# A change to a kernel

A Trainium2 kernel in raw Bass for eight cores. Each change is traced through the code before it is run; then its result is given, and at the end why.

## The inputs

From the reference program:

~~~python
kernel_name = 'mk_recurrent_d1_jaxref_2048_8c30a0'
def setup_inputs(seed: int = 0):
    np.random.seed(seed)
    _w = jnp.asarray
    def _L0_attn_setup():
        import jax, jax.numpy as jnp
        import numpy as np
        B, S, H, D = (2, 4096, 16, 128)
        HID = H * D
        C = 128
        EPS = 1e-06
        key = jax.random.key(seed)
        ks = jax.random.split(key, 9)
        sc = 0.02
        w = lambda k: jax.random.normal(k, (HID, HID), jnp.float32) * sc
        return {'x': jax.random.normal(ks[0], (B, S, HID), jnp.float32), 'Wq': w(ks[1]), 'bq': jnp.zeros((HID,), jnp.float32), 'Wk': w(ks[2]), 'bk': jnp.zeros((HID,), jnp.float32), 'Wv': w(ks[3]), 'bv': jnp.zeros((HID,), jnp.float32), 'Wo': w(ks[4]), 'bo': jnp.zeros((HID,), jnp.float32)}
    _L0_attn_in = _L0_attn_setup()
    def _L0_ffn_setup():
        import jax, jax.numpy as jnp
        import numpy as np
        EPS = 1e-05
        key = jax.random.key(seed)
        k1, k2 = jax.random.split(key)
        B, S, D_IN, D_OUT = (8, 2048, 2048, 2048)
        x = jax.random.normal(k1, (B, S, D_IN), dtype=jnp.float32)
        W = jax.random.normal(k2, (D_IN, D_OUT), dtype=jnp.float32)
        ln_w = jnp.ones((D_IN,), dtype=jnp.float32)
        ln_b = jnp.zeros((D_IN,), dtype=jnp.float32)
        return {'x': x, 'W': W, 'ln_w': ln_w, 'ln_b': ln_b}
    _L0_ffn_in = _L0_ffn_setup()
    _d = {
        "L0_attn_x": _L0_attn_in["x"],
        "L0_attn_Wq": _L0_attn_in["Wq"],
        "L0_attn_bq": _L0_attn_in["bq"],
        "L0_attn_Wk": _L0_attn_in["Wk"],
        "L0_attn_bk": _L0_attn_in["bk"],
        "L0_attn_Wv": _L0_attn_in["Wv"],
        "L0_attn_bv": _L0_attn_in["bv"],
        "L0_attn_Wo": _L0_attn_in["Wo"],
        "L0_attn_bo": _L0_attn_in["bo"],
        "L0_ffn_W": _L0_ffn_in["W"],
        "L0_ffn_ln_w": _L0_ffn_in["ln_w"],
        "L0_ffn_ln_b": _L0_ffn_in["ln_b"],
    }
    _x0 = _d["L0_attn_x"]
    _d["L0_attn_x"] = jax.random.normal(jax.random.fold_in(jax.random.key(seed), 1), (8, 4096, 2048), dtype=_x0.dtype)
    del _x0
    return _d
~~~

## The kernel

This version passes the check below. Parts that the changes do not touch are left out, as marked.

~~~python
import numpy as np
import ml_dtypes
from contextlib import ExitStack
import concourse.bass as bass
import concourse.mybir as mybir
from concourse.bass_utils import run_bass_kernel_spmd
F32 = mybir.dt.float32
BF16 = mybir.dt.bfloat16
AF = mybir.ActivationFunctionType
ALU = mybir.AluOpType
AX = mybir.AxisListType.X
S = 4096
D = 2048
H = 16
T = 1024
NP = S // T
NT = D // 128
MT = T // 128
EPS_LN = 1e-5
EPS_AT = 1e-6
N_CORES = 8
NG = 160
QK0 = 32
FO0 = 96
NCHUNK = 20
LAST_SLOT = 68
SCALE_SLOT = 20
def tern_slot(b):
    return 22 + (19 * b) // 4
TERN_AT = {tern_slot(b): b for b in range(16)}
B_AT = {tern_slot(4 * n + 3) + 3: n for n in range(4)}
def abs_step(a):
    return 17 + 2 * a if a < 7 else QK0 + 2 * (a - 7) + 1
ABS_AT = {abs_step(a): a for a in range(16)}
def ln_step(p, m):
    if p == 0:
        return FO0 + 16 * (2 + m // 4) + 1 + 4 * (m % 4)
    return FO0 + 16 * (m // 2) + 8 + 4 * (m % 2)
LN_AT = [{ln_step(p, m): (p + 1) * MT + m for m in range(MT)} if p + 1 < NP else {}
         for p in range(NP)]
def of_fo(i):
    n, m = divmod(i - FO0, 16)
    return n, m % 8, m >= 8
def turn_of_banks():
    turn = []
    for g in range(NP * NG):
        turn.append(("g", g))
        t = g - QK0
        if t == SCALE_SLOT:
            turn.append(("scale", 0))
        if t in B_AT:
            turn.append(("b", B_AT[t]))
    return turn
TURN = turn_of_banks()
PLACE = {what: k for k, what in enumerate(TURN)}
def unit(p, h, s):
    return (p * H + h) * 2 + s
def slot_units(t):
    hh, r = divmod(t, 4)
    def head(h, s):
        return (h, s) if 0 <= h < H else None
    if r == 0:
        return head(hh - 2, 1), head(hh - 1, 0), None
    if r == 1:
        return None, None, head(hh - 1, 0)
    if r == 2:
        return head(hh - 1, 0), head(hh - 1, 1), None
    return None, None, head(hh - 1, 1)
def build_nc():
    nc = bass.Bass("TRN2", target_bir_lowering=False, dynamic_dma_scratch_size=8192)
    x_in = nc.dram_tensor("x", [S, D], F32, kind="ExternalInput")
    y_out = nc.dram_tensor("y", [S, D], F32, kind="ExternalOutput")
    wv_in = nc.dram_tensor("w_v", [4, 128, 8192], F32, kind="ExternalInput")
    wqk_in = nc.dram_tensor("w_qk", [8, 128, 8192], F32, kind="ExternalInput")
    wo_in = nc.dram_tensor("w_o", [4, 128, 8192], F32, kind="ExternalInput")
    wf_in = nc.dram_tensor("w_f", [4, 128, 8192], F32, kind="ExternalInput")
    bq_in = nc.dram_tensor("b_q", [128, NT], F32, kind="ExternalInput")
    bk_in = nc.dram_tensor("b_k", [128, NT], F32, kind="ExternalInput")
    bv_in = nc.dram_tensor("b_v", [1, D], F32, kind="ExternalInput")
    bo_in = nc.dram_tensor("b_o", [1, D], F32, kind="ExternalInput")
    lnw_in = nc.dram_tensor("lnw", [128, NT], F32, kind="ExternalInput")
    lnb_in = nc.dram_tensor("lnb", [128, NT], F32, kind="ExternalInput")
    identb_in = nc.dram_tensor("identb", [128, 128], BF16, kind="ExternalInput")
    maskb_in = nc.dram_tensor("maskb", [128, 128], BF16, kind="ExternalInput")
    wscf = nc.dram_tensor("wscf", [4, 128, 8192], BF16, kind="Internal")
    with ExitStack() as ctx:
        e_ = ctx.enter_context
        def sb(name, shape, dt, cx=None):
            return (cx or ctx).enter_context(nc.sbuf_tensor(name, shape, dt))
# ... lines 90 to 101 left out
        lnw = sb("lnw_s", [128, NT], F32)
        lnb = sb("lnb_s", [128, NT], F32)
# ... lines 104 to 112 left out
        thr = sb("thr", [128, 2], F32)
# ... lines 114 to 116 left out
        with ExitStack() as cx:
# ... lines 118 to 123 left out
                am = [sb(f"am{i}", [128, 512], BF16, cy) for i in range(2)]
                cum = sb("cum", [128, 512], F32, cy)
                prod = sb("prod", [128, 512], BF16, cy)
                rz = sb("rz", [128, 512], F32, cy)
                ch = sb("ch", [128, 384], F32, cy)
                kvb = [sb(f"kvb{i}", [128, 512], BF16, cy) for i in range(2)]
            with ExitStack() as cy:
                xln = [sb(f"xln{i}", [128, D], F32, cy) for i in range(2)]
                xn = [sb(f"xn{i}", [128, D], BF16, cy) for i in range(2)]
                big = [sb(f"big{i}", [128, NT * T], BF16, cy) for i in range(2)]
                with ExitStack() as cz:
                    stg = [sb(f"stg{i}", [128, D], F32, cz) for i in range(2)]
                    tern = [sb(f"tern{i}", [128, D], BF16, cz) for i in range(4)]
                with ExitStack() as cz:
                    wpr = [sb(f"wpr{i}", [128, 2 * D], BF16, cz) for i in range(2)]
                big.append(sb("big2", [128, NT * T], BF16, cy))
                xfirst = xln + stg
        pj = [e_(nc.psum_tensor(f"pj{i}", [128, 512], F32)) for i in range(4)]
        px = [e_(nc.psum_tensor(f"px{i}", [128, 512], F32)) for i in range(2)]
        pa = e_(nc.psum_tensor("pa", [128, 512], F32))
        po = e_(nc.psum_tensor("po", [128, 512], F32))
        pxt = [t.ap().bitcast(BF16) for t in px]
        ptr = pxt + [t.ap().bitcast(BF16) for t in (pa, po)]
        def sem(name):
            return e_(nc.semaphore(name))
        s_id = sem("id")
        s_ini = sem("ini")
        s_w = [[sem(f"w{i}_{j}") for j in range(4)] for i in range(3)]
        s_x = [sem(f"x{i}") for i in range(4)]
        s_xt = [sem(f"xt{i}") for i in range(2)]
        s_xr = [sem(f"xr{i}") for i in range(4)]
        s_ys = [sem(f"ys{i}") for i in range(4)]
        s_br = [sem(f"br{i}") for i in range(2)]
        s_stg = [sem(f"stg{i}") for i in range(2)]
        s_wst = [sem(f"wst{i}") for i in range(2)]
        s_mm = sem("mm")
        s_scl = sem("scl")
        s_tr = sem("tr")
        s_bmm = sem("bmm")
        s_kt = sem("kt")
        s_a = sem("a")
# ... lines 165 to 170 left out
        s_abs = sem("abs")
        s_wp = sem("wp")
# ... lines 173 to 179 left out
        s_pseq = sem("pseq")
        s_acc = sem("acc")
        s_vseq = sem("vseq")
# ... lines 183 to 197 left out
        s_xn = sem("xn")
        s_ter = sem("ter")
        s_wsum = sem("wsum")
        s_thr = sem("thr")
        INI_ALL = 5 * 16
        def xbuf(p):
            return big[(2 * p) % 3]
        def vbuf(p):
            return big[(2 * p + 1) % 3]
        def blocks(ap):
            return ap.rearrange("p (j c) -> p j c", c=128)
        block = e_(nc.Block())
        @block.sync
        def _(sync):
            def load_first(m):
                if m >= 4:
                    sync.wait_ge(s_xn, m - 3)
                sync.dma_start(out=xfirst[m % 4][:, :],
                               in_=x_in[m * 128:(m + 1) * 128, :]
                               ).then_inc(s_x[m % 4], 16)
            def load_x(g):
                if g % MT == 0:
                    sync.wait_ge(s_nrm, g // MT * 32)
                sync.wait_ge(s_xn, g - 1)
                sync.dma_start(out=xln[g % 2][:, :],
                               in_=x_in[g * 128:(g + 1) * 128, :]
                               ).then_inc(s_x[g % 2], 16)
            def transpose_x(g):
                p, m = divmod(g, MT)
                if g == MT:
                    sync.wait_ge(s_wst[0], 8 * 16)
                    sync.wait_ge(s_wst[1], 8 * 16)
                    sync.wait_ge(s_acc, 16)
                if m == 0 and p > 1:
                    sync.wait_ge(s_mm, (p - 1) * NG)
                sync.wait_ge(s_xn, g + 1)
                sync.dma_start_transpose(
                    out=xbuf(p)[:, :].rearrange(
                        "p (i t) -> p i t", t=T)[:, :, m * 128:(m + 1) * 128],
                    in_=xn[g % 2][:, :]).then_inc(s_xt[g % 2], 16)
            def load_bias(p, e):
                k = p * 8 + e
                if 2 <= e < 6:
                    sync.wait_ge(s_vev, p * 32 + (e - 1) * 8)
                elif e >= 6:
                    sync.wait_ge(s_oev, p * 32 + (e - 5) * 8)
                elif p > 0:
                    sync.wait_ge(s_oev, (p - 1) * 32 + (e + 3) * 8)
                src = (bv_in, bo_in)[e // 4]
                n = e % 4
                sync.dma_start(
                    out=brow[k % 2][:, :],
                    in_=src[0:1, n * 512:(n + 1) * 512].broadcast_to([128, 512])
                    ).then_inc(s_br[k % 2], 16)
            def load_piece(a, second):
                n, q = divmod(a, 4)
                k = a + 16 * second
                if second:
                    if a < 2:
                        sync.wait_ge(s_abs, 15 + a)
                    else:
                        sync.wait_ge(s_wst[a % 2], 16 * (a // 2))
                        sync.wait_ge(s_acc, a - 1)
                elif a >= 2:
                    sync.wait_ge(s_abs, a - 1)
                else:
                    sync.wait_ge(s_xn, MT)
                sync.dma_start(out=stg[k % 2][:, :],
                               in_=wf_in[n, :, q * D:(q + 1) * D]
                               ).then_inc(s_stg[k % 2], 16)
            def store_piece(b):
                n, q = divmod(b, 4)
                sync.wait_ge(s_wp, b + 1)
                sync.dma_start(out=wscf[n, :, q * D:(q + 1) * D],
                               in_=wpr[b % 2][:, 0:D]).then_inc(s_wst[b % 2], 16)
            def load_xr(p, n, m):
                k = (p * 4 + n) * 8 + m
                if k >= 4:
                    sync.wait_ge(s_ys[k % 4], 16 * (k // 4))
                g = p * MT + m
                sync.dma_start(out=xy[k % 4][:, :],
                               in_=x_in[g * 128:(g + 1) * 128, n * 512:(n + 1) * 512]
                               ).then_inc(s_xr[k % 4], 16)
            def ternary(i):
                t = i - QK0
                if i in ABS_AT and ABS_AT[i] >= 2:
                    load_piece(ABS_AT[i], 0)
                if i == 15:
                    sync.wait_ge(s_mm, 14)
                    load_piece(0, 0)
                    load_piece(1, 0)
                if t == SCALE_SLOT - 1:
                    load_piece(0, 1)
                    load_piece(1, 1)
                if t - 1 in TERN_AT:
                    store_piece(TERN_AT[t - 1])
                if t - 4 in TERN_AT and TERN_AT[t - 4] + 2 < 16:
                    load_piece(TERN_AT[t - 4] + 2, 1)
            load_first(0)
            load_first(1)
            load_bias(0, 0)
            load_first(2)
            load_first(3)
            load_bias(0, 1)
# ... lines 302 to 326 left out
        def _(gpsimd):
            def load_chunk(c):
                p, ci = divmod(c, NCHUNK)
                sl = c % 3
                if c >= 3:
                    gpsimd.wait_ge(s_mm, 8 * (c - 2))
                if ci < 4:
                    src = wv_in[ci, :, :]
                elif ci < 12:
                    src = wqk_in[ci - 4, :, :]
                elif ci % 2 == 0:
                    n = (ci - 12) // 2
                    src = wscf[n, :, :]
                    if p == 0:
                        gpsimd.wait_ge(s_wst[0], 16 * (2 * n + 2))
                        gpsimd.wait_ge(s_wst[1], 16 * (2 * n + 2))
                else:
                    src = wo_in[(ci - 12) // 2, :, :]
                for j in range(4):
                    gpsimd.dma_start(out=ring[sl][:, j * D:(j + 1) * D],
                                     in_=src[:, j * D:(j + 1) * D]
                                     ).then_inc(s_w[sl][j], 16)
            def store_y(k):
                pn, m = divmod(k, 8)
                p, n = divmod(pn, 4)
                g = p * MT + m
                gpsimd.wait_ge(s_yd, k + 1)
                gpsimd.dma_start(
                    out=y_out[g * 128:(g + 1) * 128, n * 512:(n + 1) * 512],
                    in_=xy[k % 4][:, :]).then_inc(s_ys[k % 4], 16)
            chain = 0
            def chained(i):
                nonlocal chain
                chain += 1
                i.then_inc(s_pseq, 1)
                gpsimd.wait_ge(s_pseq, chain)
            def constants(b):
                n, q = divmod(b, 4)
                acc = c_b[:, n * 512:(n + 1) * 512]
                gpsimd.wait_ge(s_ter, b + 1)
                part = [stg[b % 2][:, 1024 + 512 * i:1536 + 512 * i] for i in range(2)]
                for i in range(4):
                    k = q * 4 + i
                    piece = tern[q][:, i * 512:(i + 1) * 512]
                    if k == 0:
                        chained(gpsimd.tensor_scalar(acc, piece, lnb[:, 0:1], None,
                                                     ALU.mult))
                        continue
                    chained(gpsimd.tensor_scalar(part[i % 2], piece, lnb[:, k:k + 1],
                                                 None, ALU.mult))
                    last = gpsimd.tensor_tensor(acc, acc, part[i % 2], ALU.add)
                    if i < 3:
                        chained(last)
                last.then_inc(s_acc, 1)
                gpsimd.wait_ge(s_acc, b + 1)
            load_chunk(0)
            gpsimd.wait_ge(s_xn, 3)
            load_chunk(1)
            gpsimd.wait_ge(s_mm, 6)
            load_chunk(2)
            gpsimd.wait_ge(s_ini, INI_ALL)
            for p in range(NP):
                for i in range(NG):
                    if p == 0 and i - 1 - QK0 in TERN_AT:
                        constants(TERN_AT[i - 1 - QK0])
                    c = p * NCHUNK + (i + 1) // 8 + 2
                    if i % 8 == 7 and c < NP * NCHUNK:
                        load_chunk(c)
                    k = p * NG + i - 1
                    if k > FO0 and (k % NG == NG - 1 or i - 1 >= FO0):
                        n, m, o = of_fo(k % NG)
# ... lines 398 to 400 left out
            for i in range(4):
                gpsimd.wait_ge(s_ys[i], 16 * (NP * 32 // 4))
        @block.scalar
        def _(scalar):
            chain = 0
            def chained(i):
                nonlocal chain
                chain += 1
                i.then_inc(s_aseq, 1)
                scalar.wait_ge(s_aseq, chain)
            def ln_rs(g):
# ... lines 412 to 422 left out
                scalar.activation(r2[:, r2c:r2c + 1], lst[i][:, 3:4], AF.Exp,
                                  scale=-0.5).then_inc(s_r, 1)
            def evict_qk(p, t):
                h, r = divmod(t, 4)
                j = p * 64 + t
                b = (bq, bk)[r // 2]
                scalar.wait_ge(s_mm, p * NG + QK0 + t + 1)
                bank = pj[PLACE["g", p * NG + QK0 + t] % 4]
                if j >= 2:
# ... lines 432 to 438 left out
            def recip_z(u):
                scalar.wait_ge(s_z, u + 1)
                if u > 0:
                    scalar.wait_ge(s_nrm, u)
                scalar.activation(rz[:, :], px[u % 2][:, :], AF.Ln,
                                  bias=eps_at[:, :]).then_inc(s_lnz, 1)
                scalar.wait_ge(s_lnz, u + 1)
                scalar.activation(rz[:, :], rz[:, :], AF.Exp, scale=-1.0
                                  ).then_inc(s_rz, 1)
            def state_first(u, h):
                if u % 2 == 1:
                    scalar.wait_ge(s_st, u)
                elif u >= 32:
                    scalar.wait_ge(s_st, u - 30)
                if u >= 2:
                    scalar.wait_ge(s_out, u - 1)
                scalar.copy(kvb[u % 2][:, 0:128], state[:, h * 128:(h + 1) * 128]
                            ).then_inc(s_s0, 1)
            def state_rest(u):
                scalar.wait_ge(s_ch, u + 1)
                scalar.copy(kvb[u % 2][:, 128:512], ch[:, :]).then_inc(s_s13, 1)
            def attention(p, t):
                z, a, kv = slot_units(t)
                if z:
                    recip_z(unit(p, *z))
                if a:
                    state_first(unit(p, *a), a[0])
                if kv:
                    state_rest(unit(p, *kv))
            def silu(p, n, m):
                j = (p * 4 + n) * 8 + m
                scalar.wait_ge(s_fev, j + 1)
                if j >= 8:
                    scalar.wait_ge(s_yd, j - 7)
                scalar.activation(sg[m][:, :], tf[j % 2][:, :], AF.Silu
                                  ).then_inc(s_silu, 1)
            def abs_piece(a):
                scalar.wait_ge(s_stg[a % 2], 16 * (a // 2 + 1))
                scalar.activation(stg[a % 2][:, :], stg[a % 2][:, :], AF.Abs,
                                  accum_out=wstat[:, a:a + 1]).then_inc(s_abs, 1)
            def weigh_piece(b):
                q = b % 4
                scalar.wait_ge(s_ter, b + 1)
                for i in range(4):
                    k = q * 4 + i
                    last = scalar.activation(
                        wpr[b % 2][:, i * 512:(i + 1) * 512],
                        tern[q][:, i * 512:(i + 1) * 512], AF.Copy,
                        scale=lnw[:, k:k + 1])
                last.then_inc(s_wp, 1)
            def ternary(i):
                t = i - QK0
                if i in ABS_AT:
                    abs_piece(ABS_AT[i])
                if t - 1 in TERN_AT:
                    weigh_piece(TERN_AT[t - 1])
                if t in B_AT:
                    n = B_AT[t]
                    scalar.wait_ge(s_bmm, n + 1)
                    scalar.copy(c_b[:, n * 512:(n + 1) * 512],
                                pj[PLACE["b", n] % 4][:, :]).then_inc(s_cb, 1)
            def copy_x(m):
                for half in range(2):
                    scalar.wait_ge(s_tr, 2 * m + half + 1)
                    last = scalar.copy(
                        xbuf(0)[:, :].rearrange("p (i t) -> p i t", t=T)[
                            :, half * 8:half * 8 + 8, m * 128:(m + 1) * 128],
                        blocks(ptr[(2 * m + half) % 4][:, :]))
                last.then_inc(s_xc, 1)
            scalar.dma_start(out=identb[:, :], in_=identb_in[:, :]).then_inc(s_id, 16)
            scalar.dma_start(out=maskb[:, :], in_=maskb_in[:, :]).then_inc(s_ini, 16)
            scalar.dma_start(out=bq[:, :], in_=bq_in[:, :]).then_inc(s_ini, 16)
            scalar.dma_start(out=bk[:, :], in_=bk_in[:, :]).then_inc(s_ini, 16)
            scalar.dma_start(out=lnw[:, :], in_=lnw_in[:, :]).then_inc(s_ini, 16)
            scalar.dma_start(out=lnb[:, :], in_=lnb_in[:, :]).then_inc(s_ini, 16)
            scalar.wait_ge(s_vini, 1)
            ln_rs(0)
            ln_rs(1)
            for m in range(MT):
                copy_x(m)
                if m + 2 < MT:
                    ln_rs(m + 2)
            scalar.wait_ge(s_ini, INI_ALL)
            for p in range(NP):
                for i in range(NG):
# ... lines 524 to 537 left out
        def _(vector):
            chain = 0
            def chained(i):
                nonlocal chain
                chain += 1
                i.then_inc(s_vseq, 1)
                vector.wait_ge(s_vseq, chain)
            def ln_stats(g):
                i = g % 2
                if g < MT:
                    xs = xfirst[g % 4]
                    vector.wait_ge(s_x[g % 4], 16 * (g // 4 + 1))
                else:
                    xs = xln[i]
                    vector.wait_ge(s_x[i], 16 * (2 + (g - MT) // 2 + 1))
                for j in range(4):
                    last = vector.bn_stats(bst[i][:, j * 6:(j + 1) * 6],
                                           xs[:, j * 512:(j + 1) * 512])
                chained(last)
                vector.bn_aggr(mv[i][:, :], bst[i][:, :]).then_inc(s_bn, 1)
            def ln_apply(g):
                i = g % 2
                xs = xfirst[g % 4] if g < MT else xln[i]
                vector.wait_ge(s_r, g + 1)
                if 2 <= g < MT + 2:
                    vector.wait_ge(s_tr, 2 * (g - 1))
                elif g >= MT + 2:
                    vector.wait_ge(s_xt[i], 16 * ((g - MT) // 2))
                vector.tensor_scalar(xn[i][:, :], xs[:, :], mv[i][:, 0:1],
                                     lst[i][:, 1:2], ALU.subtract, ALU.mult
                                     ).then_inc(s_xn, 1)
            def evict_v(p, n, m):
                k = p * 8 + n
                vector.wait_ge(s_mm, p * NG + n * 8 + m + 1)
                if m == 0:
                    vector.wait_ge(s_br[k % 2], 16 * (k // 2 + 1))
                c0 = m * D + n * 512
                vector.tensor_tensor(vbuf(p)[:, c0:c0 + 512],
                                     pj[PLACE["g", p * NG + n * 8 + m] % 4][:, :],
                                     brow[k % 2][:, :], ALU.add).then_inc(s_vev, 1)
            def finish_qk(p, t):
                h, r = divmod(t, 4)
# ... lines 580 to 588 left out
                vector.scalar_tensor_tensor(
                    dst[:, s * 512:(s + 1) * 512], ee[j % 2][:, :], 1.0,
                    er[j % 2][:, :], ALU.min, ALU.add).then_inc(s_kq, 1)
            def k_tokens(u):
                vector.wait_ge(s_kt, u + 1)
                if u >= 2:
                    vector.wait_ge(s_kv, u - 1)
                vector.tensor_copy(ktok[u % 2][:, :], pxt[u % 2][:, 0:512]
                                   ).then_inc(s_kft, 1)
            def mask(u):
                vector.wait_ge(s_a, u + 1)
                if u >= 2:
                    vector.wait_ge(s_out, u - 1)
                vector.tensor_tensor(
                    blocks(am[u % 2][:, :]), blocks(pa[:, :]),
                    maskb[:, :].unsqueeze(1).broadcast_to([128, 4, 128]),
                    ALU.mult).then_inc(s_am, 1)
            def sum_k(u, p, h, s):
                k = kh[h % 2][:, s * 512:(s + 1) * 512]
                vector.wait_ge(s_kq, p * 64 + h * 4 + 2 + s + 1)
                if u > 0:
                    vector.wait_ge(s_kc, u)
                vector.tensor_tensor_scan(cum[:, :], k, k, kc[:, h:h + 1],
                                          ALU.add, ALU.bypass).then_inc(s_scan, 1)
            def q_sum_k(u, h, s):
                vector.wait_ge(s_scan, u + 1)
                if u > 0:
                    vector.wait_ge(s_z, u)
                vector.tensor_tensor(prod[:, :], cum[:, :],
                                     qh[h % 2][:, s * 512:(s + 1) * 512], ALU.mult
                                     ).then_inc(s_prod, 1)
                vector.tensor_copy(kc[:, h:h + 1], cum[:, 511:512]).then_inc(s_kc, 1)
            def states(u, h):
# ... lines 622 to 630 left out
                vector.tensor_tensor(ch[:, 256:384], ch[:, 128:256], kv[:, 256:384],
                                     ALU.add).then_inc(s_ch, 1)
                vector.wait_ge(s_ch, u + 1)
                vector.wait_ge(s_s0, u + 1)
                vector.tensor_tensor(st, ch[:, 256:384], kv[:, 384:512], ALU.add
                                     ).then_inc(s_st, 1)
            def normalise(u, p, h, s):
                vector.wait_ge(s_out, u + 1)
                vector.wait_ge(s_rz, u + 1)
                vector.tensor_tensor(
                    bass.AP(vbuf(p), s * 4 * D + h * 128,
                            [[NT * T, 128], [D, 4], [1, 128]]),
                    blocks(po[:, :]), blocks(rz[:, :]), ALU.mult).then_inc(s_nrm, 1)
            def attention(p, t):
                z, a, kv = slot_units(t)
# ... lines 646 to 656 left out
            def threshold():
                vector.wait_ge(s_abs, 16)
                vector.reduce_sum(wsum[:, :], wstat[:, :], axis=AX).then_inc(s_wsum, 1)
            def threshold_out():
                tot = pj[PLACE["scale", 0] % 4]
                vector.wait_ge(s_scl, 1)
                vector.tensor_scalar(thr[:, 0:1], tot[:, 0:1], 0.5 / (D * D), None,
                                     ALU.mult)
                vector.tensor_scalar(thr[:, 1:2], tot[:, 0:1], -0.5 / (D * D), None,
                                     ALU.mult).then_inc(s_thr, 1)
            def ternary(b):
                n, q = divmod(b, 4)
                k = 16 + b
                vector.wait_ge(s_stg[k % 2], 16 * (k // 2 + 1))
                vector.wait_ge(s_thr, 1)
                if n > 0:
                    vector.wait_ge(s_acc, b - 3)
                    vector.wait_ge(s_wp, b - 3)
                chained(vector.tensor_scalar(tern[q][:, :], stg[k % 2][:, :],
                                             thr[:, 1:2], None, ALU.is_lt))
                vector.scalar_tensor_tensor(
                    tern[q][:, :], stg[k % 2][:, :], thr[:, 0:1], tern[q][:, :],
                    ALU.is_gt, ALU.subtract).then_inc(s_ter, 1)
            def evict_f(p, n, m):
                j = (p * 4 + n) * 8 + m
                i = FO0 + n * 16 + m
                vector.wait_ge(s_mm, p * NG + i + 1)
                if j >= 2:
                    vector.wait_ge(s_silu, j - 1)
                if p == 0 and m == 0:
                    vector.wait_ge(s_cb, n + 1)
                r2c = (p % 2) * MT + m
                vector.scalar_tensor_tensor(
                    tf[j % 2][:, :], pj[PLACE["g", p * NG + i] % 4][:, :], r2[:, r2c:r2c + 1],
                    c_b[:, n * 512:(n + 1) * 512], ALU.mult, ALU.add
                    ).then_inc(s_fev, 1)
            def evict_o(p, n, m):
                j = (p * 4 + n) * 8 + m
                i = FO0 + n * 16 + 8 + m
                k = p * 8 + 4 + n
                vector.wait_ge(s_mm, p * NG + i + 1)
                if m == 0:
                    vector.wait_ge(s_br[k % 2], 16 * (k // 2 + 1))
                if j >= 2:
                    vector.wait_ge(s_yd, j - 1)
                vector.tensor_tensor(to[j % 2][:, :],
                                     pj[PLACE["g", p * NG + i] % 4][:, :],
                                     brow[k % 2][:, :], ALU.add).then_inc(s_oev, 1)
                vector.wait_ge(s_oev, j + 1)
                vector.wait_ge(s_silu, j + 1)
# ... lines 707 to 709 left out
                vector.tensor_tensor(xy[j % 4][:, :], to[j % 2][:, :], xy[j % 4][:, :],
                                     ALU.add).then_inc(s_yd, 1)
            vector.memset(eps_ln[:, :], EPS_LN)
            vector.memset(eps_at[:, :], EPS_AT)
            vector.memset(ones_b[:, :], 1.0)
            vector.memset(ones_f[:, :], 1.0)
            vector.memset(kc[:, :], 0.0)
            vector.memset(state[:, :], 0.0).then_inc(s_vini, 1)
            ln_stats(0)
            ln_stats(1)
            ln_apply(0)
            vector.wait_ge(s_ini, INI_ALL)
            for p in range(NP):
                for i in range(NG):
                    t = i - QK0
                    if p == 0 and i + 2 < MT:
                        ln_stats(i + 2)
                    if p == 0 and i + 1 < MT:
                        ln_apply(i + 1)
                    if i < QK0:
                        evict_v(p, i // 8, i % 8)
                    if 0 <= t <= LAST_SLOT:
                        attention(p, t)
                    if QK0 <= i < FO0:
                        finish_qk(p, t)
# ... lines 735 to 752 left out
        def _(tensor):
            def take_bank(what):
                k = PLACE[what]
                if k >= 4:
                    kind, n = TURN[k - 4]
                    if kind == "scale":
                        tensor.wait_ge(s_thr, 1)
                    elif kind == "b":
                        tensor.wait_ge(s_cb, n + 1)
                    else:
                        p, i = divmod(n, NG)
                        if i < QK0:
                            tensor.wait_ge(s_vev, p * 32 + i + 1)
                        elif i < FO0:
                            tensor.wait_ge(s_evq, p * 64 + i - QK0 + 1)
                        elif (i - FO0) % 16 < 8:
                            tensor.wait_ge(
                                s_fev, p * 32 + (i - FO0) // 16 * 8 + i % 8 + 1)
                        else:
                            tensor.wait_ge(
                                s_oev, p * 32 + (i - FO0) // 16 * 8 + i % 8 + 1)
                return pj[k % 4]
            def wait_chunk(c, j):
                tensor.wait_ge(s_w[c % 3][j], 16 * (c // 3 + 1))
            def rows(p, i, c, src, m):
                bank = take_bank(("g", p * NG + i))
                for k in range(NT):
                    if i % 8 == 0 and k % 4 == 0:
                        wait_chunk(c, k // 4)
                    last = tensor.matmul(
                        bank[:, :], src(k, m), ring[c % 3][:, k * 512:(k + 1) * 512],
                        start=(k == 0), stop=(k == NT - 1))
                last.then_inc(s_mm, 1)
            def columns(p, h, r, c):
                bank = take_bank(("g", p * NG + QK0 + h * 4 + r))
# ... lines 788 to 799 left out
            def scores(u, p, h, s):
# ... lines 801 to 804 left out
                for j in range(4):
                    c0 = s * 512 + j * 128
                    last = tensor.transpose(pxt[u % 2][:, j * 128:(j + 1) * 128],
                                            k[:, c0:c0 + 128], identb[:, :])
                last.then_inc(s_kt, 1)
                if u > 0:
                    tensor.wait_ge(s_am, u)
                for j in range(4):
                    c0 = s * 512 + j * 128
                    last = tensor.matmul(pa[:, j * 128:(j + 1) * 128],
                                         k[:, c0:c0 + 128], q[:, c0:c0 + 128],
                                         start=True, stop=True)
                last.then_inc(s_a, 1)
            def outer(u, p, h, s):
                tensor.wait_ge(s_kft, u + 1)
                for j in range(4):
                    v0 = (s * 4 + j) * D + h * 128
                    last = tensor.matmul(px[u % 2][:, j * 128:(j + 1) * 128],
                                         ktok[u % 2][:, j * 128:(j + 1) * 128],
                                         vbuf(p)[:, v0:v0 + 128],
                                         start=True, stop=True)
                last.then_inc(s_kv, 1)
            def outputs(u, p, h, s):
                q = qh[h % 2]
# ... lines 829 to 837 left out
                for j in range(4):
# ... lines 839 to 843 left out
                    last = tensor.matmul(po[:, j * 128:(j + 1) * 128],
                                         vbuf(p)[:, v0:v0 + 128],
                                         am[u % 2][:, j * 128:(j + 1) * 128],
                                         start=False, stop=True)
                last.then_inc(s_out, 1)
            def attention(p, t):
                z, a, kv = slot_units(t)
                if z:
                    outputs(unit(p, *z), p, *z)
                if a:
                    scores(unit(p, *a), p, *a)
                if kv:
                    outer(unit(p, *kv), p, *kv)
            def ternary(t):
                if t == SCALE_SLOT:
                    bank = take_bank(("scale", 0))
                    tensor.wait_ge(s_wsum, 1)
                    tensor.matmul(bank[:, 0:1], ones_f[:, :], wsum[:, :],
                                  start=True, stop=True).then_inc(s_scl, 1)
                if t in B_AT:
                    n = B_AT[t]
                    bank = take_bank(("b", n))
                    tensor.wait_ge(s_acc, 4 * n + 4)
                    tensor.matmul(bank[:, :], ones_f[:, :],
                                  c_b[:, n * 512:(n + 1) * 512],
                                  start=True, stop=True).then_inc(s_bmm, 1)
            def transpose_x(m):
                tensor.wait_ge(s_xn, m + 1)
                if m >= 2:
                    tensor.wait_ge(s_xc, m - 1)
                for half in range(2):
                    bank = ptr[(2 * m + half) % 4]
                    for k in range(8):
                        c0 = (half * 8 + k) * 128
                        last = tensor.transpose(bank[:, k * 128:(k + 1) * 128],
                                                xn[m % 2][:, c0:c0 + 128],
                                                identb[:, :])
                    last.then_inc(s_tr, 1)
            tensor.wait_ge(s_vini, 1)
            tensor.wait_ge(s_id, 16)
            transpose_x(0)
            for p in range(NP):
                def xtile(k, m):
                    c0 = k * T + m * 128
                    return xbuf(p)[:, c0:c0 + 128]
                def otile(k, m):
                    c0 = m * D + k * 128
                    return vbuf(p)[:, c0:c0 + 128]
# ... lines 892 to 919 left out
_NC_CACHE = {}
def _get_nc():
    if "nc" not in _NC_CACHE:
        _NC_CACHE["nc"] = build_nc()
    return _NC_CACHE["nc"]
def kernel(L0_attn_x, L0_attn_Wq, L0_attn_bq, L0_attn_Wk, L0_attn_bk,
# ... lines 926 to 929 left out
    def colmajor16(v):
        return np.ascontiguousarray(
            np.asarray(v, dtype=np.float32).reshape(NT, 128).T)
    def tiles(w, width):
        w = np.asarray(w, dtype=np.float32).reshape(NT, 128, D // width, width)
        return np.ascontiguousarray(w.transpose(2, 1, 0, 3)).reshape(
            D // width, 128, NT * width)
    def row(v):
        return np.ascontiguousarray(np.asarray(v, dtype=np.float32).reshape(1, D))
    common = {
        "w_v": tiles(L0_attn_Wv, 512),
        "w_qk": np.ascontiguousarray(np.concatenate(
            [tiles(L0_attn_Wq, 256), tiles(L0_attn_Wk, 256)], axis=2)),
        "w_o": tiles(L0_attn_Wo, 512),
        "w_f": tiles(L0_ffn_W, 512),
# ... lines 945 to 962 left out
~~~

## The check

Each version is built for the chip and then run in the instruction-level simulator with its race detector on. The run must end, and the outputs must be finite and agree with the reference within bounds. A version can fail by a data race, a semaphore race, a deadlock, NaN or inf, wrong values, a read of memory that it has not written, or a refusal by the build. The simulator fills memory that was never written with NaN and refuses most reads of bytes that still belong to an earlier tile.

## Change 1, to the kernel above

~~~diff
--- before.py
+++ after.py
@@ -25,10 +25,10 @@
 NCHUNK = 20
 LAST_SLOT = 68
 SCALE_SLOT = 20
-def tern_slot(b):
-    return 22 + (19 * b) // 4
-TERN_AT = {tern_slot(b): b for b in range(16)}
-B_AT = {tern_slot(4 * n + 3) + 3: n for n in range(4)}
+def tern_slot(hb):
+    return 23 + 2 * hb
+TERN_AT = {tern_slot(hb): hb for hb in range(32)}
+B_AT = {tern_slot(8 * n + 7) + 5: n for n in range(4)}
 def abs_step(a):
     return 17 + 2 * a if a < 7 else QK0 + 2 * (a - 7) + 1
 ABS_AT = {abs_step(a): a for a in range(16)}
@@ -38,6 +38,8 @@
     return FO0 + 16 * (m // 2) + 8 + 4 * (m % 2)
 LN_AT = [{ln_step(p, m): (p + 1) * MT + m for m in range(MT)} if p + 1 < NP else {}
          for p in range(NP)]
+def stores_by(b, j):
+    return (b - j + 2) // 3
 def of_fo(i):
     n, m = divmod(i - FO0, 16)
     return n, m % 8, m >= 8
@@ -76,8 +78,8 @@
     wf_in = nc.dram_tensor("w_f", [4, 128, 8192], F32, kind="ExternalInput")
     bq_in = nc.dram_tensor("b_q", [128, NT], F32, kind="ExternalInput")
     bk_in = nc.dram_tensor("b_k", [128, NT], F32, kind="ExternalInput")
-    bv_in = nc.dram_tensor("b_v", [1, D], F32, kind="ExternalInput")
-    bo_in = nc.dram_tensor("b_o", [1, D], F32, kind="ExternalInput")
+    bv_in = nc.dram_tensor("b_v", [128, D], F32, kind="ExternalInput")
+    bo_in = nc.dram_tensor("b_o", [128, D], F32, kind="ExternalInput")
     lnw_in = nc.dram_tensor("lnw", [128, NT], F32, kind="ExternalInput")
     lnb_in = nc.dram_tensor("lnb", [128, NT], F32, kind="ExternalInput")
     identb_in = nc.dram_tensor("identb", [128, 128], BF16, kind="ExternalInput")
@@ -132,12 +134,12 @@
                 xn = [sb(f"xn{i}", [128, D], BF16, cy) for i in range(2)]
                 big = [sb(f"big{i}", [128, NT * T], BF16, cy) for i in range(2)]
                 with ExitStack() as cz:
-                    stg = [sb(f"stg{i}", [128, D], F32, cz) for i in range(2)]
-                    tern = [sb(f"tern{i}", [128, D], BF16, cz) for i in range(4)]
+                    stg = [sb(f"stg{i}", [128, D], F32, cz) for i in range(3)]
+                    tern = [sb(f"tern{i}", [128, D], BF16, cz) for i in range(2)]
                 with ExitStack() as cz:
-                    wpr = [sb(f"wpr{i}", [128, 2 * D], BF16, cz) for i in range(2)]
+                    wpr = [sb(f"wpr{i}", [128, 2 * D], BF16, cz) for i in range(3)]
                 big.append(sb("big2", [128, NT * T], BF16, cy))
-                xfirst = xln + stg
+                xfirst = xln + stg[0:2]
         pj = [e_(nc.psum_tensor(f"pj{i}", [128, 512], F32)) for i in range(4)]
         px = [e_(nc.psum_tensor(f"px{i}", [128, 512], F32)) for i in range(2)]
         pa = e_(nc.psum_tensor("pa", [128, 512], F32))
@@ -154,8 +156,8 @@
         s_xr = [sem(f"xr{i}") for i in range(4)]
         s_ys = [sem(f"ys{i}") for i in range(4)]
         s_br = [sem(f"br{i}") for i in range(2)]
-        s_stg = [sem(f"stg{i}") for i in range(2)]
-        s_wst = [sem(f"wst{i}") for i in range(2)]
+        s_stg = [sem(f"stg{i}") for i in range(3)]
+        s_wst = [sem(f"wst{i}") for i in range(3)]
         s_mm = sem("mm")
         s_scl = sem("scl")
         s_tr = sem("tr")
@@ -225,9 +227,9 @@
             def transpose_x(g):
                 p, m = divmod(g, MT)
                 if g == MT:
-                    sync.wait_ge(s_wst[0], 8 * 16)
-                    sync.wait_ge(s_wst[1], 8 * 16)
-                    sync.wait_ge(s_acc, 16)
+                    for j in range(3):
+                        sync.wait_ge(s_wst[(j + 16) % 3], 16 * stores_by(16, j))
+                    sync.wait_ge(s_acc, 64)
                 if m == 0 and p > 1:
                     sync.wait_ge(s_mm, (p - 1) * NG)
                 sync.wait_ge(s_xn, g + 1)
@@ -247,29 +249,27 @@
                 n = e % 4
                 sync.dma_start(
                     out=brow[k % 2][:, :],
-                    in_=src[0:1, n * 512:(n + 1) * 512].broadcast_to([128, 512])
+                    in_=src[:, n * 512:(n + 1) * 512]
                     ).then_inc(s_br[k % 2], 16)
-            def load_piece(a, second):
-                n, q = divmod(a, 4)
-                k = a + 16 * second
-                if second:
-                    if a < 2:
-                        sync.wait_ge(s_abs, 15 + a)
-                    else:
-                        sync.wait_ge(s_wst[a % 2], 16 * (a // 2))
-                        sync.wait_ge(s_acc, a - 1)
-                elif a >= 2:
-                    sync.wait_ge(s_abs, a - 1)
+            def load_piece(k):
+                n, q = divmod(k % 16, 4)
+                if k < 3:
+                    sync.wait_ge(s_xn, MT)
+                elif k < 19:
+                    sync.wait_ge(s_abs, k - 2)
                 else:
-                    sync.wait_ge(s_xn, MT)
-                sync.dma_start(out=stg[k % 2][:, :],
+                    b = k - 19
+                    sync.wait_ge(s_wst[(b + 16) % 3], 16 * (b // 3 + 1))
+                    sync.wait_ge(s_acc, 4 * b + 4)
+                sync.dma_start(out=stg[k % 3][:, :],
                                in_=wf_in[n, :, q * D:(q + 1) * D]
-                               ).then_inc(s_stg[k % 2], 16)
+                               ).then_inc(s_stg[k % 3], 16)
             def store_piece(b):
                 n, q = divmod(b, 4)
-                sync.wait_ge(s_wp, b + 1)
+                sync.wait_ge(s_wp, 2 * b + 2)
                 sync.dma_start(out=wscf[n, :, q * D:(q + 1) * D],
-                               in_=wpr[b % 2][:, 0:D]).then_inc(s_wst[b % 2], 16)
+                               in_=wpr[(b + 16) % 3][:, 0:D]
+                               ).then_inc(s_wst[(b + 16) % 3], 16)
             def load_xr(p, n, m):
                 k = (p * 4 + n) * 8 + m
                 if k >= 4:
@@ -280,19 +280,19 @@
                                ).then_inc(s_xr[k % 4], 16)
             def ternary(i):
                 t = i - QK0
-                if i in ABS_AT and ABS_AT[i] >= 2:
-                    load_piece(ABS_AT[i], 0)
-                if i == 15:
-                    sync.wait_ge(s_mm, 14)
-                    load_piece(0, 0)
-                    load_piece(1, 0)
-                if t == SCALE_SLOT - 1:
-                    load_piece(0, 1)
-                    load_piece(1, 1)
-                if t - 1 in TERN_AT:
-                    store_piece(TERN_AT[t - 1])
-                if t - 4 in TERN_AT and TERN_AT[t - 4] + 2 < 16:
-                    load_piece(TERN_AT[t - 4] + 2, 1)
+                if i == 14:
+                    sync.wait_ge(s_mm, 13)
+                    load_piece(0)
+                    load_piece(1)
+                    load_piece(2)
+                if i - 1 in ABS_AT:
+                    load_piece(ABS_AT[i - 1] + 3)
+                if t - 1 in TERN_AT and TERN_AT[t - 1] % 2 == 1:
+                    store_piece(TERN_AT[t - 1] // 2)
+                if t - 4 in TERN_AT and TERN_AT[t - 4] % 2 == 1:
+                    b = TERN_AT[t - 4] // 2
+                    if b < 13:
+                        load_piece(b + 19)
             load_first(0)
             load_first(1)
             load_bias(0, 0)
@@ -338,8 +338,9 @@
                     n = (ci - 12) // 2
                     src = wscf[n, :, :]
                     if p == 0:
-                        gpsimd.wait_ge(s_wst[0], 16 * (2 * n + 2))
-                        gpsimd.wait_ge(s_wst[1], 16 * (2 * n + 2))
+                        for j in range(3):
+                            gpsimd.wait_ge(s_wst[(j + 16) % 3],
+                                           16 * stores_by(4 * n + 4, j))
                 else:
                     src = wo_in[(ci - 12) // 2, :, :]
                 for j in range(4):
@@ -360,25 +361,23 @@
                 chain += 1
                 i.then_inc(s_pseq, 1)
                 gpsimd.wait_ge(s_pseq, chain)
-            def constants(b):
-                n, q = divmod(b, 4)
+            def constants(k):
+                n, i = divmod(k, 16)
+                b = k // 4
                 acc = c_b[:, n * 512:(n + 1) * 512]
-                gpsimd.wait_ge(s_ter, b + 1)
-                part = [stg[b % 2][:, 1024 + 512 * i:1536 + 512 * i] for i in range(2)]
-                for i in range(4):
-                    k = q * 4 + i
-                    piece = tern[q][:, i * 512:(i + 1) * 512]
-                    if k == 0:
-                        chained(gpsimd.tensor_scalar(acc, piece, lnb[:, 0:1], None,
-                                                     ALU.mult))
-                        continue
-                    chained(gpsimd.tensor_scalar(part[i % 2], piece, lnb[:, k:k + 1],
-                                                 None, ALU.mult))
-                    last = gpsimd.tensor_tensor(acc, acc, part[i % 2], ALU.add)
-                    if i < 3:
-                        chained(last)
-                last.then_inc(s_acc, 1)
-                gpsimd.wait_ge(s_acc, b + 1)
+                piece = tern[b % 2][:, (k % 4) * 512:(k % 4 + 1) * 512]
+                half = 1024 + 512 * (k % 2)
+                part = stg[(b + 16) % 3][:, half:half + 512]
+                gpsimd.wait_ge(s_ter, k // 2 + 1)
+                if i == 0:
+                    gpsimd.tensor_scalar(acc, piece, lnb[:, 0:1], None, ALU.mult
+                                         ).then_inc(s_acc, 1)
+                else:
+                    chained(gpsimd.tensor_scalar(part, piece, lnb[:, i:i + 1], None,
+                                                 ALU.mult))
+                    gpsimd.wait_ge(s_acc, k)
+                    gpsimd.tensor_tensor(acc, acc, part, ALU.add).then_inc(s_acc, 1)
+            gpsimd.wait_ge(s_x[0], 16)
             load_chunk(0)
             gpsimd.wait_ge(s_xn, 3)
             load_chunk(1)
@@ -388,7 +387,9 @@
             for p in range(NP):
                 for i in range(NG):
                     if p == 0 and i - 1 - QK0 in TERN_AT:
-                        constants(TERN_AT[i - 1 - QK0])
+                        constants(2 * TERN_AT[i - 1 - QK0])
+                    if p == 0 and i - 2 - QK0 in TERN_AT:
+                        constants(2 * TERN_AT[i - 2 - QK0] + 1)
                     c = p * NCHUNK + (i + 1) // 8 + 2
                     if i % 8 == 7 and c < NP * NCHUNK:
                         load_chunk(c)
@@ -473,18 +474,18 @@
                 scalar.activation(sg[m][:, :], tf[j % 2][:, :], AF.Silu
                                   ).then_inc(s_silu, 1)
             def abs_piece(a):
-                scalar.wait_ge(s_stg[a % 2], 16 * (a // 2 + 1))
-                scalar.activation(stg[a % 2][:, :], stg[a % 2][:, :], AF.Abs,
+                scalar.wait_ge(s_stg[a % 3], 16 * (a // 3 + 1))
+                scalar.activation(stg[a % 3][:, :], stg[a % 3][:, :], AF.Abs,
                                   accum_out=wstat[:, a:a + 1]).then_inc(s_abs, 1)
-            def weigh_piece(b):
-                q = b % 4
-                scalar.wait_ge(s_ter, b + 1)
-                for i in range(4):
-                    k = q * 4 + i
+            def weigh_piece(hb):
+                b = hb // 2
+                scalar.wait_ge(s_ter, hb + 1)
+                for i in range(2):
+                    c0 = (hb % 2) * 1024 + i * 512
+                    k = (2 * hb + i) % 16
                     last = scalar.activation(
-                        wpr[b % 2][:, i * 512:(i + 1) * 512],
-                        tern[q][:, i * 512:(i + 1) * 512], AF.Copy,
-                        scale=lnw[:, k:k + 1])
+                        wpr[(b + 16) % 3][:, c0:c0 + 512],
+                        tern[b % 2][:, c0:c0 + 512], AF.Copy, scale=lnw[:, k:k + 1])
                 last.then_inc(s_wp, 1)
             def ternary(i):
                 t = i - QK0
@@ -664,19 +665,20 @@
                                      ALU.mult)
                 vector.tensor_scalar(thr[:, 1:2], tot[:, 0:1], -0.5 / (D * D), None,
                                      ALU.mult).then_inc(s_thr, 1)
-            def ternary(b):
-                n, q = divmod(b, 4)
+            def ternary(hb):
+                b = hb // 2
                 k = 16 + b
-                vector.wait_ge(s_stg[k % 2], 16 * (k // 2 + 1))
+                c0 = (hb % 2) * 1024
+                t = tern[b % 2][:, c0:c0 + 1024]
+                w = stg[k % 3][:, c0:c0 + 1024]
+                vector.wait_ge(s_stg[k % 3], 16 * (k // 3 + 1))
                 vector.wait_ge(s_thr, 1)
-                if n > 0:
-                    vector.wait_ge(s_acc, b - 3)
-                    vector.wait_ge(s_wp, b - 3)
-                chained(vector.tensor_scalar(tern[q][:, :], stg[k % 2][:, :],
-                                             thr[:, 1:2], None, ALU.is_lt))
-                vector.scalar_tensor_tensor(
-                    tern[q][:, :], stg[k % 2][:, :], thr[:, 0:1], tern[q][:, :],
-                    ALU.is_gt, ALU.subtract).then_inc(s_ter, 1)
+                if b >= 2:
+                    vector.wait_ge(s_acc, 2 * hb - 6)
+                    vector.wait_ge(s_wp, hb - 3)
+                chained(vector.tensor_scalar(t, w, thr[:, 1:2], None, ALU.is_lt))
+                vector.scalar_tensor_tensor(t, w, thr[:, 0:1], t, ALU.is_gt,
+                                            ALU.subtract).then_inc(s_ter, 1)
             def evict_f(p, n, m):
                 j = (p * 4 + n) * 8 + m
                 i = FO0 + n * 16 + m
@@ -716,16 +718,19 @@
             vector.memset(kc[:, :], 0.0)
             vector.memset(state[:, :], 0.0).then_inc(s_vini, 1)
             ln_stats(0)
+            ln_apply(0)
             ln_stats(1)
-            ln_apply(0)
-            vector.wait_ge(s_ini, INI_ALL)
+            ln_apply(1)
+            ln_stats(2)
             for p in range(NP):
                 for i in range(NG):
                     t = i - QK0
+                    if p == 0 and i + 3 < MT:
+                        ln_stats(i + 3)
                     if p == 0 and i + 2 < MT:
-                        ln_stats(i + 2)
-                    if p == 0 and i + 1 < MT:
-                        ln_apply(i + 1)
+                        ln_apply(i + 2)
+                    if p == 0 and i == QK0:
+                        vector.wait_ge(s_ini, INI_ALL)
                     if i < QK0:
                         evict_v(p, i // 8, i % 8)
                     if 0 <= t <= LAST_SLOT:
@@ -863,7 +868,7 @@
                 if t in B_AT:
                     n = B_AT[t]
                     bank = take_bank(("b", n))
-                    tensor.wait_ge(s_acc, 4 * n + 4)
+                    tensor.wait_ge(s_acc, 16 * n + 16)
                     tensor.matmul(bank[:, :], ones_f[:, :],
                                   c_b[:, n * 512:(n + 1) * 512],
                                   start=True, stop=True).then_inc(s_bmm, 1)
@@ -935,7 +940,8 @@
         return np.ascontiguousarray(w.transpose(2, 1, 0, 3)).reshape(
             D // width, 128, NT * width)
     def row(v):
-        return np.ascontiguousarray(np.asarray(v, dtype=np.float32).reshape(1, D))
+        return np.ascontiguousarray(np.tile(
+            np.asarray(v, dtype=np.float32).reshape(1, D), (128, 1)))
     common = {
         "w_v": tiles(L0_attn_Wv, 512),
         "w_qk": np.ascontiguousarray(np.concatenate(
~~~

### Trace

1. Hunks in order.
- `tern_slot`, `TERN_AT`, `B_AT`: 32 half-pieces, slots 23 to 85 by twos. `B_AT` slots are 42, 58, 74, 90.
- `stores_by`: count of stores per slot.
- `b_v`, `b_o`: now `[128, D]`; the broadcast is gone from `load_bias`, and `row` tiles on the host.
- `stg` 2 to 3, `tern` 4 to 2, `wpr` 2 to 3, `xfirst = xln + stg[0:2]`.
- `s_stg`, `s_wst`: three each.
- sync: `transpose_x` waits, `load_piece`, `store_piece`, `ternary`.
- gpsimd: chunk waits on `s_wst`, `constants(k)` per 512 columns, a new wait on `s_x[0]`, two calls per half-piece.
- scalar: `abs_piece` modulo 3, `weigh_piece(hb)`.
- vector: `ternary(hb)` on 1024 columns, reordered layer-norm start, `s_ini` wait moved to `i == QK0`.
- tensor: `s_acc` threshold 16n + 16.

2. Space. The old block is 2·8192 + 4·4096 = 32768 bytes; the new one is 3·8192 + 2·4096 = 32768. `wpr` takes 3·8192 = 24576 in the other branch, and `big2` takes 32768 over the same bytes. No growth. `wpr[i]` starts where `stg[i]` starts and has the same 8192 bytes.

3. Do the biases stay right? The DRAM tensor is `[128, D]`, the slice `src[:, n*512:(n+1)*512]` is `[128, 512]`, and `np.tile(..., (128, 1))` gives equal rows. The values are the same.

4. First pass of loads. Pieces 0, 1, 2 are loaded at `i == 14` after `s_xn >= 8`, so the `xfirst` readers of `stg[0]` and `stg[1]` are finished. For k = 3, `s_abs >= 1` covers piece 0 in `stg[0]`. For k = 18, `s_abs >= 16` covers piece 15, also in `stg[0]`. `ABS_AT[i - 1] + 3` runs 3 to 18, each once. `abs_piece(15)` waits `s_stg[0] >= 96`: pieces 0, 3, 6, 9, 12, 15 are six loads. Agrees.

5. Second-pass reloads. k = 19 gives b = 0 and waits `s_wst[1] >= 16` and `s_acc >= 4`, then refills `stg[1]`, which held piece b = 0 (16 % 3 = 1). k = 31 gives b = 12: `s_wst[1] >= 80`, `s_acc >= 52`. Stores 0, 3, 6, 9, 12 make five. `stores_by(16, j)` is 6, 5, 5, total 16; `stores_by(4, j)` is 2, 1, 1. The counts hold.

6. Does the reordered layer norm hang? `ln_apply(0)` needs `s_r >= 1`, for which scalar runs `ln_rs(0)` after `s_vini`, already incremented; `ln_apply(1)` needs `ln_rs(1)`, which scalar runs before `copy_x(0)`. At i = 0, `ln_apply(2)` waits `s_tr >= 2`, met by `transpose_x(0)`, and `s_r >= 3`, met after `copy_x(0)`. `ln_stats(7)` at i = 4 needs the load that waits `s_xn >= 4`; by then six applies have been issued. `ln_rs` is partly hidden, but nothing printed forms a cycle. `evict_v` reads `brow` under `s_br`, not `s_ini`. The gpsimd wait `s_x[0] >= 16` is met by load 0; the next increment of that semaphore needs `s_xn >= 1`, so it follows that load's data.

7. `tern` reuse. `ternary(4)` (b = 2, `tern[0]` left half) waits `s_acc >= 2` and `s_wp >= 1`: constants 0, 1 and weigh 0 have read that half. `ternary(31)` waits `s_acc >= 56` and `s_wp >= 28`, covering constants up to 55 and weigh up to 27, the readers of half 27. Closed by these waits.

8. `weigh_piece` against the raw weights in `stg`. For hb = 0 it writes `wpr[1][:, 0:1024]`, bytes 0 to 2047 of `stg[1]`, after `s_ter >= 1`. Half 0 reads `stg[1][:, 0:1024]`, bytes 0 to 4095, and has finished. For hb = 1 it writes bytes 2048 to 4095, also in the consumed half. No clash with half 1, bytes 4096 to 8191.

9. Does the scratch `part` fall only on consumed weights? `half = 1024 + 512 * (k % 2)` and `part = stg[(b + 16) % 3][:, half:half + 512]` put it in the upper half. Take k = 1: b = 0, i = 1, so `part = stg[1][:, 1536:2048]`, bytes 6144 to 8191. The wait is `s_ter >= k // 2 + 1 = 1`, which says only that `ternary(0)`, the reader of columns 0:1024, is done. `ternary(1)` has `w = stg[16 % 3][:, 1024:2048]`, which contains those columns, and it reads `w` twice, for `is_lt` and `is_gt`.

10. Is there another order between them? `constants(1)` is called at t = 25, and `ternary(1)` has slot 25 on vector. `ternary(1)` waits `s_stg[1] >= 96` and `s_thr >= 1`; b < 2, so there is no `s_acc` wait. On gpsimd, the chain and `s_acc >= 1` concern gpsimd's own work. The last `load_chunk` before it, at i = 55, waits `s_mm >= 56`. Reuse of four banks makes that imply evictions only up to about group 51, well before vector's step 57. Nothing makes the Pool write follow the Vector read.

11. Middle trip, k = 4: hb = 2, b = 1. At t = 28 gpsimd, after `s_ter >= 3`, writes `stg[2][:, 1024:1536]`. `ternary(3)` at slot 29 reads `stg[2][:, 1024:2048]` under no gpsimd wait. k = 5 writes 1536:2048 at t = 29, likewise with `s_ter >= 3`. Here the write is nominally a slot earlier than the read, so raw weights can be replaced by products of `lnb` (zero in these inputs); those would ternarize to 0 and spoil `wscf`.

12. Last trip, k = 60: i = 12, b = 15, `s_ter >= 31`, writing `stg[1][:, 1024:1536]`. `ternary(31)` reads it and waits `s_acc >= 56`, which is constants up to 55, not 60. The gap is in every piece. In the old code `s_ter >= b + 1` meant that the whole piece had been consumed, so the upper half was free; splitting the piece removed that cover.

13. Remaining deadlines. The `b` matmul for n = 3 is at t = 90 and waits `s_acc >= 64`; `constants(63)` is called at t = 87. The last store is at t = 86, and the chunk needing it is loaded at i = 127, t = 95. `evict_f` for n = 3 is at i = 144. No cycle appears.

14. Weighing. The first fault expected is the unordered pair of step 9: the gpsimd write of `part` in `constants(1)` against the vector read of the unconsumed half in `ternary(1)`. It is absent of order on every schedule, so the race detector should report it. Wrong weights would follow on schedules where the write lands first, but that outcome comes after the race. The forecast is a data race.

Verdict before the run: it fails with a data race (chance of passing: 4 in 100).

### Result

The version failed with a data race.

~~~text
RaceCondition: Single-core race (core 0)
READ(stg1) without proper synchronization with prior op WRITE(stg1) which is Pool instruction #46, but this READ is only synchronized with Pool instructions through #4.
Prior Instruction I-643 :  PL TensorScalarPtr out=[dt.float32@stg1_set+1536:[[2048, 128], [1, 512]]] in=[dt.bfloat16@tern0_set+512:[[2048, 128], [1, 512]], dt.float32@lnb_s_set+1:[[16, 128], [1, 1]]] op0=AluOpType.mult reverse0=False op1=AluOpType.bypass reverse1=False apply_transpose=False is_tensor_scalar_addr=False is_scalar_tensor_tensor=False is_tensor_tensor_scan=False negate_second_output=False  update:S[pseq]++1
Current Instruction I-5234 : DVE TensorScalarPtr out=[dt.bfloat16@tern0_set+1024:[[2048, 128], [1, 1024]]] in=[dt.float32@stg1_set+1024:[[2048, 128], [1, 1024]], dt.float32@thr_set+1:[[2, 128], [1, 1]]] op0=AluOpType.is_lt reverse0=False op1=AluOpType.bypass reverse1=False apply_transpose=False is_tensor_scalar_addr=False is_scalar_tensor_tensor=False is_tensor_tensor_scan=False negate_second_output=False  update:S[vseq]++1
~~~

## Trying a fix

Step 9 found it: Pool instruction #46 writes stg1+1536 as `part` of `constants(1)`, while `ternary(1)` reads stg1+1024, 1024 wide. The split wait `k // 2 + 1` set it off; every piece needs `s_ter` at 2b + 2 first, because `part` lies in the upper half, which `ternary(2 * b + 1)` reads.

~~~diff
--- before.py
+++ after.py
@@ -369,5 +369,5 @@
                 half = 1024 + 512 * (k % 2)
                 part = stg[(b + 16) % 3][:, half:half + 512]
-                gpsimd.wait_ge(s_ter, k // 2 + 1)
+                gpsimd.wait_ge(s_ter, 2 * b + 2)
                 if i == 0:
                     gpsimd.tensor_scalar(acc, piece, lnb[:, 0:1], None, ALU.mult
~~~

Both reads of the upper half precede the increment to 2b + 2, so every write of `part` follows them. The new risk is a cycle: `constants(4 * b)` now waits for `ternary(2 * b + 1)`, which waits only for `s_acc` of 4b - 4, supplied by earlier constants, and for earlier weighing. Chunks are loaded ahead, so no cycle appears. The `s_wst` totals stand. A hidden fault in the reordered start or at `s_acc` remains possible. Chance of passing: 85 in 100.

The patched version passed the check.

The run confirms that no race, hang or wrong value is left in the simulator; the patched version was not run on a chip. The patch cures the fault. It gives up the overlap of `constants` on a left half with `ternary` on the right half, and also holds the blocks with `i == 0`, which write no `part`. "which waits only for `s_acc`" is false: `ternary` also waits on `s_stg` and `s_thr`.

## Why change 1 failed

Scratch borrowed from an input buffer may be written only after the last read of the bytes it covers. The old kernel ternarized the whole piece before `s_ter` reached b + 1, so that wait protected the borrowed half. The Trainium skill's overview says engines run independently and unsynchronized access to the same memory is a real hazard. With `lnb` zero, an early write would turn raw weights into zeros.

The trace in hindsight. Step 9 decided it. Step 10 closed the other orders, with one count off: "evictions only up to about group 51". The turn list puts the `scale` bank after group 52, so group 55 takes the bank of group 52, and `s_mm >= 56` implies evictions through 52. The conclusion stands, since that is still short of vector's step 57. The slot of `ternary(1)` on vector rests on left-out loop lines, as the no-cycle remarks of step 6 do in part on `ln_rs`. The first run confirms that no hidden wait orders the pair. Steps 11 and 12 show the same gap in later pieces, which the patched version closes with the same line.

To carry over. When a work unit is split into halves and a semaphore then counts halves, recheck every scratch area borrowed from the input buffer: the smaller count may no longer show that the borrowed columns have been read.
